# A change to a kernel

A Trainium2 kernel in raw Bass. Each change is traced through the code before it is run; then its result is given, and at the end why.

## The inputs

From the reference program:

~~~python
kernel_name = 'mk_conv_attn_hybrid_d2_conv_nhwc128_r4_824e5c'
~~~

The reference program's inputs, by name, type and shape:

~~~text
x: float32 [16, 16, 16, 32]
L0_conv_w_qkv: float32 [32, 384]
L0_conv_w_out: float32 [128, 32]
L0_conv_b_out: float32 [32]
L0_conv_g_ln: float32 [32]
L0_conv_b_ln: float32 [32]
L1_attn_Wq: float32 [32, 32]
L1_attn_Wk: float32 [32, 32]
L1_attn_Wv: float32 [32, 32]
L1_ffn_W: float32 [32, 32]
L1_ffn_V: float32 [32, 32]
L1_ffn_gamma: float32 [32]
L1_ffn_beta: float32 [32]
~~~

## The kernel

This version passes the check below. Parts that the changes do not touch are left out, as marked.

~~~python
from contextlib import ExitStack
import numpy as np
import concourse.bass as bass
from concourse import mybir
ALU = mybir.AluOpType
ACT = mybir.ActivationFunctionType
F32 = mybir.dt.float32
BF16 = mybir.dt.bfloat16
I32 = mybir.dt.int32
AX_X = mybir.AxisListType.X
P = 128
def conv_attn_rnn(nc, x, w_qkv, w_out, b_out, g_ln, b_ln, w_q, w_k, w_v, w_ffn, v_ffn, gamma, beta, out):
    B, HH, WW, C = x.shape
    T = HH * WW
    G = P // C
    R = B // G
    HALVES = T // P
    HEADS = w_out.shape[0] // C
    TW = HALVES * P
    RC = G * HALVES * C
    ATTN_SCALE = float(C) ** -0.5
# ... lines 22 to 34 stand in the diff
            return ctx.enter_context(nc.sbuf_tensor(name, shape, dt))
        def sem(name):
            return ctx.enter_context(nc.semaphore(name))
        bank = [ctx.enter_context(nc.psum_tensor(f"bank{i}", [P, 512], F32)) for i in range(8)]
        x_tok = sb("x_tok", [P, R, HALVES, G, C])
        wqkv4 = sb("wqkv4", [P, 3 * P])
        wqk4_b = sb("wqk4_b", [P, 2 * P], BF16)
        wout_sb = sb("wout_sb", [P, C])
        wout_sum = sb("wout_sum", [P, 1])
        wout_c = sb("wout_c", [P, C])
        wout_bd = sb("wout_bd", [P, HEADS, C])
        wv_t = sb("wv_t", [P, C])
# ... lines 47 to 58 left out
        vT_bd = sb("vT_bd", [P, P])
        score_bd = sb("score_bd", [P, P])
        ident = sb("ident", [P, P])
        ident_b = sb("ident_b", [P, P], BF16)
        rep_id = sb("rep_id", [C, G, C])
        negid_b = sb("negid_b", [P, P], BF16)
# ... lines 65 to 77 left out
        xnT = sb("xnT", [P, R, TW])
        xnT_b = sb("xnT_b", [P, R, TW], BF16)
        xn1 = sb("xn1", [P, R, HALVES, G, C + 1])
        xb = sb("xb", [P, R, G * HALVES, C])
        qmax_b = sb("qmax_b", [P, R, HALVES, G, HEADS], BF16)
        kmax_b = sb("kmax_b", [P, R, G], BF16)
        qshift = sb("qshift", [P, R, P], BF16)
        kshift = sb("kshift", [P, R, P], BF16)
# ... lines 86 to 90 left out
        z4 = sb("z4", [P, R, G * HALVES, HEADS * C])
        z = sb("z", [P, R, G * HALVES, C])
        zg = sb("zg", [P, R, G * HALVES, C])
        sq = sb("sq", [P, 3, R, G * HALVES, C])
        ln_sum = sb("ln_sum", [P, 3, R, G * HALVES])
        ln_mean = sb("ln_mean", [P, 3, R, G * HALVES])
        ln_ve = sb("ln_ve", [P, 3, R, G * HALVES])
        ln_rs = sb("ln_rs", [P, 3, R, G * HALVES])
        t1 = sb("t1", [P, R, G * HALVES, C])
        tc = sb("tc", [P, 2, R, G * HALVES, C])
        tn = sb("tn", [P, 2, R, HALVES, G, C])
        tnT = sb("tnT", [P, R, TW])
# ... lines 103 to 112 stand in the diff
        tn2T = sb("tn2T", [P, R, TW])
        wxT = sb("wxT", [P, R, TW])
        bn_stats = sb("bn_stats", [P, R, 6])
        bn_mv = sb("bn_mv", [P, 2])
        bn_in = sb("bn_in", [P, 2])
        bn_tot = sb("bn_tot", [P, 2])
        bn_sc = sb("bn_sc", [P, 8])
        wxn = sb("wxn", [P, STRIDE, R, CHUNKS])
        ys = sb("ys", [P, R, CHUNKS, STRIDE])
        warm = sb("warm", [P, WARM, R, CHUNKS])
        out_tok = sb("out_tok", [P, R, HALVES, G, C])
        diff = sb("diff", [P, R, CHUNKS - 1])
        worst = sb("worst", [P, 2])
        again = sb("again", [1, 1], I32)
        state = sb("state", [P, R, STRIDE])
# ... lines 128 to 135 left out
        s_rows = sem("s_rows")
# ... lines 137 to 153 left out
        s_negA = sem("s_negA")
        s_shA = sem("s_shA")
        s_qk = sem("s_qk")
        s_expA = sem("s_expA")
        s_gram = sem("s_gram")
        s_gramS = sem("s_gramS")
# ... lines 160 to 162 left out
        s_z4 = sem("s_z4")
# ... lines 164 to 169 left out
        s_tn = [sem(f"s_tn{n}") for n in range(2)]
        s_T = sem("s_T")
        s_tnT = sem("s_tnT")
        s_tnTb = sem("s_tnTb")
        s_u = sem("s_u")
        s_uT = sem("s_uT")
        s_uTb = sem("s_uTb")
        s_v1 = sem("s_v1")
        s_maxB = sem("s_maxB")
        s_redB = sem("s_redB")
        s_negB = sem("s_negB")
        s_shB = sem("s_shB")
# ... lines 182 to 187 stand in the diff
        s_wx = sem("s_wx")
        s_wxS = sem("s_wxS")
        s_bnin = sem("s_bnin")
        s_bnp = sem("s_bnp")
        s_bnve = sem("s_bnve")
# ... lines 193 to 200 stand in the diff
        s_worst = sem("s_worst")
        s_votes = sem("s_votes")
        s_flag = sem("s_flag")
        s_mm = sem("s_mm")
        s_state = sem("s_state")
        s_kept = sem("s_kept")
# ... lines 207 to 212 stand in the diff
        block = ctx.enter_context(nc.Block())
        @block.sync
        def _(sp):
            for r in range(R):
                for h in range(HALVES):
                    sp.dma_start(x_tok[:, r, h], batches(x, r, h)).then_inc(s_x[r], 16)
            sp.dma_start(wout_sb[:], w_out).then_inc(s_wout, 16)
            sp.dma_start(brow[C:C + 1, :], b_out.rearrange("(a c) -> a c", a=1)).then_inc(s_wout, 16)
            def store(time):
                for r in range(R):
                    sp.wait_ge(s_fin, time * R + r + 1)
                    for h in range(HALVES):
# ... lines 225 to 231 left out
        def _(pool):
            count = [0]
            def link(ins):
                count[0] += 1
                ins.then_inc(s_pool, 1)
# ... lines 237 to 240 left out
            link(pool.memset(ident[:], 0.0))
            select(ident[:], ALU.not_equal, 1.0, 0, [[-1, P]]).then_inc(s_ident, 1)
# ... lines 243 to 251 left out
            def gn_cast(r):
                pool.wait_ge(s_xnT, r + 1)
                pool.tensor_copy(xnT_b[:, r], xnT[:, r]).then_inc(s_xnTb, 1)
# ... lines 255 to 281 left out
            def heads(r):
                pool.wait_ge(s_z4, G * (r + 1))
                link(pool.tensor_tensor(z4[:, r, :, 0:2 * C], z4[:, r, :, 0:2 * C], z4[:, r, :, 2 * C:4 * C], ALU.add))
                pool.tensor_tensor(z[:, r], z4[:, r, :, 0:C], z4[:, r, :, C:2 * C], ALU.add).then_inc(s_z, 1)
                pool.wait_ge(s_z, r + 1)
                pool.tensor_tensor(zg[:, r], z[:, r], gln_bc[:, None, :].broadcast_to([P, 8, C]),
                                   ALU.mult).then_inc(s_zg, 1)
# ... lines 289 to 291 left out
            def cast(src, dst, ready, done, r):
                pool.wait_ge(ready, r + 1)
                pool.tensor_copy(dst[:, r], src[:, r]).then_inc(done, 1)
            def casts(r):
                cast(tnT, tnT_b, s_tnT, s_tnTb, r)
                cast(uT, uT_b, s_uT, s_uTb, r)
            for r in range(2):
                heads(r)
                power(0, r)
                power(1, r)
            heads(2)
# ... lines 303 to 305 left out
            heads(3)
# ... lines 307 to 316 left out
            pool.memset(state[:, :, 0:STRIDE - 1], 0.0).then_inc(s_kept, 1)
            with step_by_step(pool):
                with pool.Fori(0, CHUNKS) as j:
                    pool.wait_ge(s_state, (j + 1) * STRIDE + 1)
                    pool.tensor_copy(ys[:, :, bass.ds(j, 1), :], state[:, :, None, :]).then_inc(s_kept, 1)
        @block.scalar
        def _(act):
# ... lines 324 to 326 left out
            for n, w in enumerate((gamma, beta)):
                at = 3 * P + 5 * C + n
                act.dma_start(w_raw[:, at:at + 1], w.rearrange("(c a) -> c a", a=1)).then_inc(s_wraw, 16)
            act.dma_start(gln_bc[:], g_ln.partition_broadcast(P)).then_inc(s_lnp, 16)
            act.dma_start(bln_bc[:], b_ln.partition_broadcast(P)).then_inc(s_lnp, 16)
            def evac(dst, src, ready, n, done):
                act.wait_ge(ready, n)
                act.copy(dst, src).then_inc(done, 1)
            evac(wqkv4[:], bank[0][:, 0:3 * P], s_rep, 1, s_wqkv4)
            evac(small4[:], bank[1][:, 0:5 * C + 2], s_rep, 2, s_small4)
            for r in range(R):
                evac(xn1[:, r, :, :, 0:C], bank[4 + r][:, 0:256].rearrange("p (h g c) -> p h g c", h=2, g=G),
                     s_xnk, r + 1, s_xn1)
            def exp_a(r):
                for g in range(G):
                    act.wait_ge(s_qk, r * G + g + 1)
                    act.activation(eqk[:, r, g], bank[g][:], ACT.Exp).then_inc(s_expA, 1)
            def square(n, src, r):
                act.wait_ge(s_sqin[n], r + 1)
                act.activation(sq[:, n, r], src[:, r], ACT.Square).then_inc(s_sq[n], 1)
            def square_z(r):
                act.wait_ge(s_z, r + 1)
                act.activation(sq[:, 0, r], z[:, r], ACT.Square).then_inc(s_sq[0], 1)
            def gram_out(r):
                evac(gram[:, r], bank[4][0:C + 1, :], s_gram, r + 1, s_gramS)
            def project(r):
                evac(tnT[:, r], bank[5][:, 0:TW], s_T, r + 1, s_tnT)
# ... lines 354 to 359 stand in the diff
                    act.activation(probsT[:, r, g], bank[g][:, 0:3 * P], ACT.Exp).then_inc(s_expB, 1)
            def finish(r):
                evac(tn2T[:, r], bank[4][:, 0:TW], s_T2, r + 1, s_tn2T)
                evac(wxT[:, r], bank[4][:, 0:TW], s_wx, r + 1, s_wxS)
            def square_1(r):
                square(1, tc[:, 0], r)
            def square_2(r):
                square(2, tc[:, 1], r)
            exp_a(0)
            gram_out(0)
            for r in range(1, R):
                exp_a(r)
                square_z(r - 1)
                if r == R - 1:
                    project(0)
                    project(1)
                gram_out(r)
                if r < R - 1:
                    square_1(r - 1)
            square_z(3)
            square_1(2)
            exp_b(0)
# ... lines 382 to 418 stand in the diff
            def link(ins):
                count[0] += 1
                ins.then_inc(s_dve, 1)
                dve.wait_ge(s_dve, count[0])
            dve.memset(qshift[:], 0.0)
            dve.memset(kshift[:], 0.0)
            dve.memset(sshift[:], 0.0)
            dve.memset(ones_f[:], 1.0)
            dve.memset(xn1[:, :, :, :, C:], 1.0)
            dve.memset(proj[:], 0.0).then_inc(s_rows, 1)
            dve.wait_ge(s_rows, 1)
            dve.wait_ge(s_ident, 1)
            dve.tensor_copy(ident_b[:], ident[:])
            link(dve.tensor_scalar(negid_b[:], ident[:], -1.0, None, ALU.mult))
            def gn_stats_of(r):
                dve.wait_ge(s_xT, r + 1)
                link(dve.bn_stats(gn_stats[:, r], bank[4 + r][:, 0:TW]))
                link(dve.bn_aggr(gn_mv[:, r], gn_stats[:, r]))
                dve.tensor_scalar(gn_ve[:, r:r + 1], gn_mv[:, r, 1:2], EPS, None, ALU.add).then_inc(s_gnve, 1)
            def gn_apply(r):
                dve.wait_ge(s_gnrs, r + 1)
                dve.tensor_scalar(xnT[:, r], bank[4 + r][:, 0:TW], gn_mv[:, r, 0:1], gn_rs[:, r:r + 1],
# ... lines 441 to 443 left out
            dve.tensor_copy(wqk4_b[:], wqkv4[:, 0:2 * P]).then_inc(s_wqkb, 1)
# ... lines 445 to 451 left out
            def weights():
# ... lines 453 to 464 left out
                dve.wait_ge(s_small4, 1)
                dve.tensor_tensor(small_bd[:], small4[:, 0:5 * C].rearrange("p (n c) -> p n c", n=5)[:, :, None, :]
                                  .broadcast_to([P, 5, G, C]), blockmask[:, None].broadcast_to([P, 5, G, C]),
                                  ALU.mult).then_inc(s_wprep, 1)
                link(dve.tensor_reduce(bsum[C:C + 1, :], brow[C:C + 1, :], AX_X, ALU.add))
                link(dve.tensor_scalar(bsum[C:C + 1, :], bsum[C:C + 1, :], 1.0 / C, None, ALU.mult))
                link(dve.tensor_scalar(proj[C:C + 1, 0:C], brow[C:C + 1, :], bsum[C:C + 1, 0:1], None, ALU.subtract))
                link(dve.memset(proj[C:C + 1, P:P + 1], 1.0))
                dve.wait_ge(s_wpe, 2)
                dve.tensor_copy(proj[0:C, 0:P], bank[3][0:C, 0:P]).then_inc(s_wev, 1)
                dve.wait_ge(s_wpe, 3)
                dve.tensor_scalar(score_bd[:], bank[2][:, 0:P], ATTN_SCALE, None, ALU.mult)
# ... lines 477 to 483 stand in the diff
                    dve.wait_ge(s_maxA, r * G + g + 1)
                    dve.tensor_reduce(qmax_b[:, r, :, g, :],
                                      bank[g][:, 0:256].rearrange("p (h e d) -> p h e d", h=2, d=C), AX_X, ALU.max)
# ... lines 487 to 494 stand in the diff
                    dve.wait_ge(s_ctx, 2 * r + half + 1)
                    ins = dve.reciprocal(ksum_r[:, r, 2 * half:2 * half + 2], m[half][:, :, P])
                link(ins)
                for g in range(G):
                    ins = dve.scalar_tensor_tensor(
                        out=ctxo[:, r, g, 0:P], in0=m[g // 2][:, g % 2, 0:P], scalar=ksum_r[:, r, g:g + 1],
# ... lines 501 to 508 stand in the diff
                    link(dve.reciprocal(rq, o[:, :, P:P + HEADS]))
                    dve.tensor_tensor(z4[:, r].rearrange("p (h g) (e c) -> p g h e c", h=2, e=HEADS)[:, g],
                                      o[:, :, 0:P].rearrange("p h (e c) -> p h e c", e=HEADS),
                                      rq[:, :, :, None].broadcast_to([P, 2, HEADS, C]), ALU.mult).then_inc(s_z4, 1)
            def bc(t):
                return t[:, :, None].broadcast_to([P, G * HALVES, C])
            def variance(n, r):
                dve.wait_ge(s_sq[n], r + 1)
                link(dve.tensor_reduce(ln_sum[:, n, r], sq[:, n, r], AX_X, ALU.add))
                dve.tensor_scalar(ln_ve[:, n, r], ln_sum[:, n, r], 1.0 / C, EPS, ALU.mult, ALU.add).then_inc(s_ve[n], 1)
            def center(n, src, r):
                link(dve.tensor_reduce(ln_mean[:, n, r], src[:, r], AX_X, ALU.add))
                link(dve.tensor_scalar(ln_mean[:, n, r], ln_mean[:, n, r], 1.0 / C, None, ALU.mult))
                dve.tensor_tensor(tc[:, n - 1, r], src[:, r], bc(ln_mean[:, n, r]), ALU.subtract).then_inc(s_sqin[n], 1)
# ... lines 523 to 527 left out
                dve.wait_ge(s_rs[0], r + 1)
                dve.wait_ge(s_zg, r + 1)
                link(dve.tensor_tensor(zg[:, r], zg[:, r], bc(ln_rs[:, 0, r]), ALU.mult))
                dve.wait_ge(s_xb, r + 1)
                link(dve.tensor_tensor(t1[:, r], zg[:, r], xb[:, r], ALU.add))
                center(1, t1, r)
            def max_b(r):
                for g in range(G):
                    dve.wait_ge(s_maxB, r * G + g + 1)
                    dve.tensor_reduce(smax_b[:, r, 0, g:g + 1], bank[g][:, 0:P], AX_X, ALU.max)
                    dve.tensor_reduce(smax_b[:, r, 1, g:g + 1], bank[g][:, P:3 * P], AX_X, ALU.max).then_inc(s_redB, 1)
            def shift_b(r):
# ... lines 540 to 547 stand in the diff
                link(dve.tensor_tensor(t2[:, r], attn[:, r], t1[:, r], ALU.add))
                center(2, t2, r)
            def wx_stats(r):
                dve.wait_ge(s_wxS, r + 1)
                link(dve.bn_stats(bn_stats[:, r], wxT[:, r]))
            weights()
            max_a(0)
# ... lines 555 to 575 stand in the diff
            normalize(1, 2)
            max_b(1)
            variance(0, 3)
            shift_b(1)
            gain(3)
# ... lines 581 to 592 stand in the diff
            wx_stats(R - 1)
            link(dve.bn_aggr(bn_mv[:], bn_stats[:].rearrange("p r n -> p (r n)")))
            link(dve.tensor_copy(bn_in[:, 0:1], bn_mv[:, 0:1]))
            dve.scalar_tensor_tensor(out=bn_in[:, 1:2], in0=bn_mv[:, 0:1], scalar=bn_mv[:, 0:1], in1=bn_mv[:, 1:2],
                                     op0=ALU.mult, op1=ALU.add).then_inc(s_bnin, 1)
            dve.wait_ge(s_bnp, 1)
            link(dve.tensor_copy(bn_tot[:], bank[6][:, 0:2]))
            link(dve.tensor_tensor(bn_sc[:, 2:3], bn_tot[:, 0:1], bn_tot[:, 0:1], ALU.mult))
            link(dve.tensor_tensor(bn_sc[:, 3:4], bn_tot[:, 1:2], bn_sc[:, 2:3], ALU.subtract))
            dve.tensor_scalar(bn_sc[:, 0:1], bn_sc[:, 3:4], EPS, None, ALU.add).then_inc(s_bnve, 1)
            dve.wait_ge(s_bnrs, 1)
# ... lines 604 to 610 stand in the diff
                for r in range(R):
                    dve.wait_ge(s_yT, time * R + r + 1)
                    dve.tensor_tensor(
                        out_tok[:, r].rearrange("p h g c -> p (h g c)"), bank[4 + r][:, 0:TW],
                        t2[:, r].rearrange("p k c -> p (k c)"), ALU.add).then_inc(s_fin, 1)
            dve.memset(state[:, :, STRIDE - 1:], 0.0).then_inc(s_state, 1)
            residual(0)
            link(dve.tensor_tensor(diff[:], warm[:, WARM - 1, :, 1:], ys[:, :, 0:CHUNKS - 1, STRIDE - 1], ALU.subtract))
            link(dve.tensor_tensor(diff[:], diff[:], diff[:], ALU.mult))
            link(dve.tensor_reduce(worst[:, 0:1], diff[:].rearrange("p r j -> p (r j)"), AX_X, ALU.max))
            dve.tensor_scalar(worst[:, 1:2], worst[:, 0:1], AGREE ** 2, None, ALU.is_gt).then_inc(s_worst, 1)
# ... lines 622 to 627 left out
        def _(pe):
            def rows(t, g):
                return t[C * g:C * (g + 1)]
# ... lines 631 to 635 left out
            for r in range(R):
                pe.wait_ge(s_x[r], 16 * HALVES)
                for h in range(HALVES):
                    ins = pe.transpose(bank[4 + r][:, h * P:(h + 1) * P], x_tok[:, r, h].rearrange("p g c -> p (g c)"),
                                       ident[:])
                ins.then_inc(s_xT, 1)
            for r in range(R):
                pe.wait_ge(s_xnT, r + 1)
                for h in range(HALVES):
                    ins = pe.transpose(bank[4 + r][:, h * P:(h + 1) * P], xnT[:, r, h * P:(h + 1) * P], ident[:])
                ins.then_inc(s_xnk, 1)
            pe.wait_ge(s_wqkv4, 1)
            pe.transpose(bank[2][:, 0:C], wqkv4[0:C, 2 * P:3 * P], ident[0:C, 0:C]).then_inc(s_wpe, 1)
            pe.wait_ge(s_wev, 1)
            pe.wait_ge(s_wprep, 1)
            pe.matmul(bank[3][0:C, 0:P], wv_t[:], wout_bd[:].rearrange("p h c -> p (h c)"),
                      start=True, stop=True).then_inc(s_wpe, 1)
            pe.wait_ge(s_wprep, 2)
            bd = [small_bd[:, n].rearrange("p g c -> p (g c)") for n in range(5)]
            pe.matmul(bank[2][:, 0:P], bd[0], bd[1], start=True, stop=True)
            for n in range(3):
                ins = pe.transpose(bank[2][:, (n + 1) * P:(n + 2) * P], bd[2 + n], ident[:])
            ins.then_inc(s_wpe, 1)
            def max_a(r):
                if r == 0:
# ... lines 661 to 671 stand in the diff
                    pe.matmul(bank[g][:, 256:512], rows(wqk4_b, g)[:, P:2 * P], rows(xnT_b, g)[:, r, :],
                              start=True, stop=True).then_inc(s_maxA, 1)
            def neg_a(r):
                if r == 0:
# ... lines 676 to 694 stand in the diff
                    for h in range(HALVES):
                        pe.matmul(bank[g][:, h * P:(h + 1) * P], sel32[:, h * G + g, :], qshift[:, r],
                                  start=False, stop=True, skip_group_check=True)
                    for h in range(HALVES):
                        ins = pe.matmul(bank[g][:, 256 + h * P:256 + (h + 1) * P], sel4[:, g, :], kshift[:, r],
                                        start=False, stop=True, skip_group_check=True)
# ... lines 701 to 707 stand in the diff
                        ins = pe.matmul(bank[4][0:C + 1, g * P:(g + 1) * P], xn1[:, r, h, g, :],
                                        eqk[:, r, g, 256 + h * P:256 + (h + 1) * P], start=(h == 0), stop=(h == 1))
# ... lines 710 to 725 stand in the diff
                    ins.then_inc(s_out, 1)
            def turn(r):
                if r == 1:
                    pe.wait_ge(s_tnT, 1)
                if r == 2:
                    pe.wait_ge(s_ctxS, 2 * R)
                if r >= 2:
                    pe.wait_ge(s_shB, r - 1)
                pe.wait_ge(s_tn[0], r + 1)
                for h in range(HALVES):
                    ins = pe.transpose(bank[5][:, h * P:(h + 1) * P], tn[:, 0, r, h].rearrange("p g c -> p (g c)"),
                                       ident[:])
                ins.then_inc(s_T, 1)
            def project(r):
                if r:
                    pe.wait_ge(s_v1, r)
                pe.wait_ge(s_tnT, r + 1)
                pe.matmul(bank[6][:, 0:TW], score_bd[:], tnT[:, r], start=True, stop=True)
                for h in range(HALVES):
                    ins = pe.matmul(bank[6][:, 256 + h * P:256 + (h + 1) * P], tnT[:, r, h * P:(h + 1) * P],
                                    wvT_bd[:], start=True, stop=True)
                ins.then_inc(s_u, 1)
            def max_b(r):
# ... lines 749 to 754 left out
                else:
                    pe.wait_ge(s_expA, R * G)
                for h in range(HALVES):
                    for g in range(G):
                        pe.matmul(bank[g][:, h * P:h * P + (h + 1) * P], rows(uT_b, g)[:, r, h * P:(h + 1) * P],
                                  rows(tnT_b, g)[:, r, 0:(h + 1) * P], start=(h == 0), stop=True,
                                  skip_group_check=(h == 1))
                for g in range(G):
                    for h in range(HALVES):
                        ins = pe.matmul(bank[g][:, 2 * h * P:(2 * h + 1) * P], ident_b[:], mask_ts[:],
                                        start=False, stop=True, skip_group_check=True)
# ... lines 766 to 771 stand in the diff
                for g in range(G):
                    pe.wait_ge(s_redB, r * G + g + 1)
                    pe.matmul(bank[g][:, 256 * ks:256 * ks + TW - ks * P], rows(tnT, g)[:, r, ks * P:(ks + 1) * P],
                              rows(uT, g)[:, r, ks * P:TW], start=(ks == 0), stop=True,
                              skip_group_check=(ks == 1))
            def masks(r):
                for g in range(G):
                    for ks in range(HALVES):
                        pe.matmul(bank[g][:, 256 * ks:256 * ks + P], ident_b[:], mask_st[:],
                                  start=False, stop=True, skip_group_check=True)
            def shifts_b(r):
                pe.wait_ge(s_shB, r + 1)
                for g in range(G):
                    for ks in range(HALVES):
                        for qs in range(ks, HALVES):
                            at = 256 * ks + (qs - ks) * P
# ... lines 788 to 809 stand in the diff
                    pe.wait_ge(s_wxS, r)
                for h in range(HALVES):
                    ins = pe.transpose(bank[4][:, h * P:(h + 1) * P], tn[:, 1, r, h].rearrange("p g c -> p (g c)"),
                                       ident[:])
                ins.then_inc(s_T2, 1)
            def ffn(r):
                pe.wait_ge(s_tn2T, r + 1)
                pe.matmul(bank[4][:, 0:TW], wT_bd[:], tn2T[:, r], start=True, stop=True).then_inc(s_wx, 1)
# ... lines 818 to 836 stand in the diff
            turn(1)
            project(1)
# ... lines 839 to 845 stand in the diff
            masks(0)
# ... lines 847 to 905 stand in the diff
                                           ys[:, r, js].rearrange("p j m -> p (j m)"), ident[:])
                    ins.then_inc(s_yT, 1)
            back(0)
            pe.wait_ge(s_worst, 1)
            pe.matmul(bank[0][0:1, 0:1], worst[:, 1:2], ones_f[:], start=True, stop=True).then_inc(s_votes, 1)
# ... lines 911 to 919 stand in the diff
_INS = ["x", "L0_conv_w_qkv", "L0_conv_w_out", "L0_conv_b_out", "L0_conv_g_ln", "L0_conv_b_ln", "L1_attn_Wq",
        "L1_attn_Wk", "L1_attn_Wv", "L1_ffn_W", "L1_ffn_V", "L1_ffn_gamma", "L1_ffn_beta"]
def kernel(**inputs):
    import concourse.bacc as _bacc
    from concourse.bass_utils import run_bass_kernel_spmd as _run
    nc = _bacc.Bacc("TRN2", target_bir_lowering=False, num_devices=1)
    arrays, args = {}, []
    for name in _INS:
        a = np.ascontiguousarray(inputs[name])
        arrays[f"in_{name}_dram"] = a
        args.append(nc.dram_tensor(f"in_{name}_dram", a.shape, mybir.dt.from_np(a.dtype), kind="ExternalInput").ap())
    shape = np.asarray(inputs["x"]).shape
# ... lines 932 to 935 left out
~~~

## The check

Each version is built for the chip and then run in the instruction-level simulator with its race detector on. The run must end, and the outputs must be finite and agree with the reference within bounds. A version can fail by a data race, a semaphore race, a deadlock, NaN or inf, wrong values, a read of memory that it has not written, or a refusal by the build. The simulator fills memory that was never written with NaN and refuses most reads of bytes that still belong to an earlier tile.

## Change 1, to the kernel above

~~~diff
--- before.py
+++ after.py
@@ -22,13 +22,11 @@
     MASKED = -1e30
     EPS = 1e-5
     assert (P, G, R, HALVES, HEADS) == (128, 4, 4, 2, 4)
-    STRIDE = 4
+    STRIDE = 8
     CHUNKS = T // STRIDE
     WARM = 12
-    LEAD = WARM // STRIDE
+    LEAD = -(-WARM // STRIDE)
     STEPS = WARM + STRIDE
-    CHAINS = 2
-    RPC = R // CHAINS
     AGREE = 2.0 ** -20
     with ExitStack() as ctx:
         def sb(name, shape, dt=F32):
@@ -103,10 +101,11 @@
         tnT_b = sb("tnT_b", [P, R, TW], BF16)
         uT = sb("uT", [P, R, TW])
         uT_b = sb("uT_b", [P, R, TW], BF16)
-        v1 = sb("v1", [P, R, HALVES, G, C + 1])
+        v1 = sb("v1", [P, R, HALVES, G, 2 * C])
         smax_b = sb("smax_b", [P, R, HALVES, G], BF16)
         sshift = sb("sshift", [P, R, P], BF16)
         probsT = eqk[:, :, :, 0:3 * P]
+        pvT = z4[:].rearrange("p r k c -> p r (k c)")[:, :, 0:2 * TW].rearrange("p r (b t) -> p r b t", b=2)
         psum_r = sb("psum_r", [P, R, G * HALVES])
         attn = sb("attn", [P, R, G * HALVES, C])
         t2 = sb("t2", [P, R, G * HALVES, C])
@@ -182,6 +181,8 @@
         s_st = sem("s_st")
         s_expB = sem("s_expB")
         s_pv = sem("s_pv")
+        s_pvT = sem("s_pvT")
+        s_pvk = sem("s_pvk")
         s_attn = sem("s_attn")
         s_T2 = sem("s_T2")
         s_tn2T = sem("s_tn2T")
@@ -193,8 +194,8 @@
         s_bnrs = sem("s_bnrs")
         s_wxn = sem("s_wxn")
         s_zero = sem("s_zero")
-        s_pre = [sem(f"s_pre{c}") for c in range(CHAINS)]
-        s_y = [sem(f"s_y{c}") for c in range(CHAINS)]
+        s_pre = sem("s_pre")
+        s_y = sem("s_y")
         s_yT = sem("s_yT")
         s_fin = sem("s_fin")
         s_stored = sem("s_stored")
@@ -207,6 +208,9 @@
         def batches(dram, r, h):
             rows = dram.rearrange("(g r) (h q) w c -> r h (q w) g c", g=G, h=HALVES)
             return rows[r, h]
+        def place(s):
+            at = (s - WARM) // STRIDE
+            return (s - WARM) % STRIDE, at, max(0, -at)
         def step_by_step(engine):
             engine.wait_ge(s_flag, 1)
             return engine.If(engine.value_load(again[0:1, 0:1], min_val=0, max_val=P) > 0)
@@ -354,6 +358,9 @@
                 evac(uT[:, r], bank[6][:, 0:TW], s_u, r + 1, s_uT)
                 evac(v1[:, r, :, :, 0:C], bank[6][:, 256:512].rearrange("p (h g c) -> p h g c", h=2, g=G),
                      s_u, r + 1, s_v1)
+            def values_out(r):
+                for b in range(2):
+                    evac(pvT[:, r, b], bank[7][:, b * TW:(b + 1) * TW], s_pv, 2 * r + b + 1, s_pvT)
             def exp_b(r):
                 for g in range(G):
                     act.wait_ge(s_st, r * G + g + 1)
@@ -382,37 +389,38 @@
             project(2)
             square_1(3)
             exp_b(1)
+            values_out(0)
+            project(3)
             square_2(0)
-            project(3)
             exp_b(2)
+            values_out(1)
+            finish(0)
             square_2(1)
-            finish(0)
             exp_b(3)
+            values_out(2)
+            finish(1)
             square_2(2)
-            finish(1)
+            values_out(3)
+            finish(2)
             square_2(3)
-            finish(2)
             finish(3)
             for s in range(STEPS):
-                j0 = max(0, LEAD - s // STRIDE)
-                for c in range(CHAINS):
-                    rr = slice(c * RPC, (c + 1) * RPC)
-                    dst = warm[:, s, rr, j0:] if s < WARM else ys[:, rr, :, s - WARM]
-                    if s == 0:
-                        act.wait_ge(s_wxn, 1)
-                        src = wxn[:, 0, rr, 0:CHUNKS - j0]
-                    else:
-                        act.wait_ge(s_pre[c], s)
-                        src = bank[2 * c + s % 2][:, 0:RPC * CHUNKS].rearrange("p (r j) -> p r j", r=RPC)[:, :, j0:]
-                    if s == 0 and c == 0:
-                        act.wait_ge(s_rows, 2)
-                    act.activation(dst, src, ACT.Sigmoid).then_inc(s_y[c], 1)
+                m, at, j0 = place(s)
+                dst = warm[:, s, :, j0:] if s < WARM else ys[:, :, :, s - WARM]
+                if s == 0:
+                    act.wait_ge(s_rows, 2)
+                    act.wait_ge(s_wxn, 1)
+                    src = wxn[:, m, :, 0:CHUNKS - j0]
+                else:
+                    act.wait_ge(s_pre, s)
+                    src = bank[s % 2][:, 0:R * CHUNKS].rearrange("p (r j) -> p r j", r=R)[:, :, j0:]
+                act.activation(dst, src, ACT.Sigmoid).then_inc(s_y, 1)
             with step_by_step(act):
                 with act.Fori(0, CHUNKS) as j:
                     act.wait_ge(s_kept, j + 1)
                     for m in range(STRIDE):
                         act.wait_ge(s_mm, j * STRIDE + (m + 1))
-                        act.activation(state[:, :, m], bank[m][:, 0:R], ACT.Sigmoid).then_inc(s_state, 1)
+                        act.activation(state[:, :, m], bank[m % 4][:, 0:R], ACT.Sigmoid).then_inc(s_state, 1)
         @block.vector
         def _(dve):
             count = [0]
@@ -477,7 +485,8 @@
                 dve.tensor_copy(wvT_bd[:], bank[2][:, P:2 * P])
                 dve.tensor_copy(wT_bd[:], bank[2][:, 2 * P:3 * P])
                 dve.tensor_copy(vT_bd[:], bank[2][:, 3 * P:4 * P]).then_inc(s_wev, 1)
-                dve.memset(v1[:, :, :, :, C:], 1.0)
+                dve.memset(v1[:, :, :, :, C + 1:], 0.0)
+                dve.memset(v1[:, :, :, :, C:C + 1], 1.0)
                 dve.memset(warm[:, :, :, 0:LEAD], 0.0).then_inc(s_rows, 1)
             def max_a(r):
                 for g in range(G):
@@ -487,8 +496,8 @@
                     dve.tensor_reduce(kmax_b[:, r, g:g + 1], bank[g][:, 256:512], AX_X, ALU.max).then_inc(s_redA, 1)
             def shift_a(r):
                 dve.wait_ge(s_negA, r + 1)
-                dve.tensor_copy(qshift[0:32, r], bank[7][0:32, 0:P])
-                dve.tensor_copy(kshift[0:G, r], bank[7][0:G, P:2 * P]).then_inc(s_shA, 1)
+                dve.tensor_copy(qshift[0:32, r], bank[5][0:32, 384:])
+                dve.tensor_copy(kshift[0:G, r], bank[6][0:G, 384:]).then_inc(s_shA, 1)
             def contexts(r):
                 m = [bank[5 + half][:, 0:272].rearrange("p (g n) -> p g n", g=2) for half in range(2)]
                 for half in range(2):
@@ -501,8 +510,8 @@
                         in1=blockmask[:].rearrange("p h c -> p (h c)"), op0=ALU.mult, op1=ALU.mult)
                     if g % 2:
                         ins.then_inc(s_ctxS, 1)
-            def heads(r):
-                for g in range(G):
+            def heads(r, gs):
+                for g in gs:
                     dve.wait_ge(s_out, r * G + g + 1)
                     o = bank[(7, 4)[g % 2]][:, 0:264].rearrange("p (h n) -> p h n", h=2)
                     rq = qsum_r[:, r, g].rearrange("p (h e) -> p h e", h=2)
@@ -540,8 +549,8 @@
                 dve.wait_ge(s_negB, r + 1)
                 dve.tensor_copy(sshift[0:8, r], bank[5][0:8, 0:P]).then_inc(s_shB, 1)
             def attend(r):
-                dve.wait_ge(s_pv, r + 1)
-                pv = bank[7][:, 0:264].rearrange("p (k n) -> p k n", n=C + 1)
+                dve.wait_ge(s_pvk, r + 1)
+                pv = bank[7][:].rearrange("p (k n) -> p k n", n=2 * C)
                 link(dve.reciprocal(psum_r[:, r], pv[:, :, C]))
                 dve.tensor_tensor(attn[:, r], pv[:, :, 0:C], bc(psum_r[:, r]), ALU.mult).then_inc(s_attn, 1)
                 dve.wait_ge(s_attn, r + 1)
@@ -555,21 +564,22 @@
             shift_a(0)
             for r in range(R):
                 if r >= 1:
-                    heads(r - 1)
+                    heads(r - 1, (0, 1))
+                if r + 1 < R:
+                    max_a(r + 1)
+                    shift_a(r + 1)
+                if r >= 1:
+                    heads(r - 1, (2, 3))
                 if r >= 2:
                     normalize(1, r - 2)
-                if r + 1 < R:
-                    max_a(r + 1)
+                contexts(r)
                 if r >= 1:
                     variance(0, r - 1)
-                if r + 1 < R:
-                    shift_a(r + 1)
-                contexts(r)
                 if 1 <= r < R - 1:
                     gain(r - 1)
                     variance(1, r - 1)
             max_b(0)
-            heads(3)
+            heads(3, range(G))
             shift_b(0)
             gain(2)
             variance(1, 2)
@@ -581,12 +591,11 @@
             variance(1, 3)
             normalize(1, 3)
             for r in range(R):
-                attend(r)
                 if r + 2 < R:
                     max_b(r + 2)
+                    shift_b(r + 2)
+                attend(r)
                 variance(2, r)
-                if r + 2 < R:
-                    shift_b(r + 2)
                 normalize(2, r)
                 if r >= 1:
                     wx_stats(r - 1)
@@ -604,7 +613,8 @@
             link(dve.tensor_tensor(bn_sc[:, 4:5], bn_sc[:, 1:2], gam4, ALU.mult))
             link(dve.tensor_tensor(bn_sc[:, 5:6], bn_tot[:, 0:1], bn_sc[:, 4:5], ALU.mult))
             link(dve.tensor_tensor(bn_sc[:, 6:7], bet4, bn_sc[:, 5:6], ALU.subtract))
-            for m in range(STRIDE):
+            for s in range(STRIDE):
+                m = place(s)[0]
                 dve.tensor_scalar(wxn[:, m], wxT[:].rearrange("p r (j m) -> p m r j", m=STRIDE)[:, m],
                                   bn_sc[:, 4:5], bn_sc[:, 6:7], ALU.mult, ALU.add).then_inc(s_wxn, 1)
             def residual(time):
@@ -661,11 +671,11 @@
                     pe.wait_ge(s_wqkb, 1)
                     pe.wait_ge(s_small4, 1)
                     pe.wait_ge(s_wev, 3)
-                else:
-                    pe.wait_ge(s_expA, r * G)
                 pe.wait_ge(s_xnTb, r + 1)
                 for h in range(HALVES):
                     for g in range(G):
+                        if r and h == 0:
+                            pe.wait_ge(s_expA, (r - 1) * G + g + 1)
                         pe.matmul(bank[g][:, h * P:(h + 1) * P], rows(xnT_b, g)[:, r, h * P:(h + 1) * P],
                                   rows(wqk4_b, g)[:, 0:P], start=True, stop=True)
                 for g in range(G):
@@ -676,19 +686,18 @@
                     pe.wait_ge(s_xn1, R)
                     pe.wait_ge(s_const, 2)
                 pe.wait_ge(s_redA, G * (r + 1))
-                pe.matmul(bank[7][0:32, 0:P], qmax_b[:, r].rearrange("p h g e -> p (h g e)"), negid_b[:],
+                pe.matmul(bank[5][0:32, 384:], qmax_b[:, r].rearrange("p h g e -> p (h g e)"), negid_b[:],
                           start=True, stop=True)
-                pe.matmul(bank[7][0:G, P:2 * P], kmax_b[:, r], negid_b[:], start=True, stop=True).then_inc(s_negA, 1)
+                pe.matmul(bank[6][0:G, 384:], kmax_b[:, r], negid_b[:], start=True, stop=True).then_inc(s_negA, 1)
             def queries(r):
                 for g in range(G):
                     pe.wait_ge(s_redA, r * G + g + 1)
                     pe.matmul(bank[g][:, 0:256], rows(wqkv4, g)[:, 0:P], rows(xnT, g)[:, r, :],
                               start=True, stop=True)
-            def keys(r):
-                for h in range(HALVES):
-                    for g in range(G):
-                        pe.matmul(bank[g][:, 256 + h * P:256 + (h + 1) * P], rows(xnT, g)[:, r, h * P:(h + 1) * P],
-                                  rows(wqkv4, g)[:, P:2 * P], start=False, stop=True, skip_group_check=True)
+            def keys(r, h):
+                for g in range(G):
+                    pe.matmul(bank[g][:, 256 + h * P:256 + (h + 1) * P], rows(xnT, g)[:, r, h * P:(h + 1) * P],
+                              rows(wqkv4, g)[:, P:2 * P], start=False, stop=True, skip_group_check=True)
             def shifts_a(r):
                 pe.wait_ge(s_shA, r + 1)
                 for g in range(G):
@@ -701,7 +710,7 @@
                     ins.then_inc(s_qk, 1)
             def grams(r):
                 if r:
-                    pe.wait_ge(s_z4, G * r)
+                    pe.wait_ge(s_z4, G * (r - 1) + 2 if r + 1 < R else G * r)
                 for g in range(G):
                     pe.wait_ge(s_expA, r * G + g + 1)
                     for h in range(HALVES):
@@ -710,16 +719,20 @@
                 ins.then_inc(s_gram, 1)
             def contexts(r):
                 pe.wait_ge(s_gramS, r + 1)
+                if r + 1 < R:
+                    pe.wait_ge(s_shA, r + 2)
                 for g in range(G):
                     ins = pe.matmul(bank[5 + g // 2][:, 136 * (g % 2):136 * (g % 2) + P + 1],
                                     gram[:, r, g * P:(g + 1) * P], proj[:], start=True, stop=True)
                     if g % 2:
                         ins.then_inc(s_ctx, 1)
-            def outs(r):
-                for g in range(G):
+            def outs(r, gs):
+                for g in gs:
                     pe.wait_ge(s_ctxS, 2 * r + g // 2 + 1)
                     if r * G + g >= 2:
                         pe.wait_ge(s_z4, r * G + g - 1)
+                    if g == 3 and r + 2 < R:
+                        pe.wait_ge(s_gramS, r + 2)
                     for h in range(HALVES):
                         ins = pe.matmul(bank[(7, 4)[g % 2]][:, h * 132:(h + 1) * 132], eqk[:, r, g, h * P:(h + 1) * P],
                                         ctxo[:, r, g, :], start=True, stop=True)
@@ -766,6 +779,7 @@
                     ins.then_inc(s_maxB, 1)
             def neg_b(r):
                 pe.wait_ge(s_redB, G * (r + 1))
+                pe.wait_ge(s_tnT, min(r + 2, R))
                 pe.matmul(bank[5][0:8, 0:P], smax_b[:, r].rearrange("p h g -> p (h g)"), negid_b[:],
                           start=True, stop=True).then_inc(s_negB, 1)
             def scores(r, ks):
@@ -788,22 +802,26 @@
                             ins = pe.matmul(bank[g][:, at:at + P], sel8[:, qs * G + g, :], sshift[:, r],
                                             start=False, stop=True, skip_group_check=True)
                     ins.then_inc(s_st, 1)
-            def values(r):
+            def values(r, b):
                 if r:
                     pe.wait_ge(s_attn, r)
                 else:
                     pe.wait_ge(s_z4, G * R)
                 pe.wait_ge(s_v1, r + 1)
-                for g in range(G):
+                for g in (2 * b, 2 * b + 1):
                     pe.wait_ge(s_expB, r * G + g + 1)
-                    for qs in range(HALVES):
-                        k = qs * G + g
-                        o = bank[7][:, k * (C + 1):(k + 1) * (C + 1)]
-                        for ks in range(qs + 1):
-                            at = 256 * ks + (qs - ks) * P
-                            ins = pe.matmul(o, probsT[:, r, g, at:at + P], v1[:, r, ks, g, :],
-                                            start=(ks == 0), stop=(ks == qs))
+                    for ks in range(HALVES):
+                        ins = pe.matmul(bank[7][64 * (g % 2):64 * (g % 2) + 64, b * TW + ks * P:(b + 1) * TW],
+                                        v1[:, r, ks, g, :], probsT[:, r, g, 256 * ks:TW + ks * P],
+                                        start=(ks == 0), stop=(ks == 1))
                 ins.then_inc(s_pv, 1)
+            def values_back(r):
+                pe.wait_ge(s_pvT, 2 * (r + 1))
+                for h in range(HALVES):
+                    for b in range(2):
+                        ins = pe.transpose(bank[7][:, (2 * h + b) * P:(2 * h + b + 1) * P],
+                                           pvT[:, r, b, h * P:(h + 1) * P], ident[:])
+                ins.then_inc(s_pvk, 1)
             def turn_2(r):
                 pe.wait_ge(s_tn[1], r + 1)
                 if r:
@@ -818,19 +836,25 @@
             max_a(0)
             queries(0)
             neg_a(0)
-            keys(0)
+            keys(0, 0)
+            keys(0, 1)
             shifts_a(0)
             for r in range(R):
                 if r >= 1:
-                    outs(r - 1)
+                    outs(r - 1, (0, 1))
                 if r + 1 < R:
                     max_a(r + 1)
                     grams(r)
                     queries(r + 1)
                     neg_a(r + 1)
+                    outs(r - 1, (2,) if r else ())
+                    keys(r + 1, 0)
+                    outs(r - 1, (3,) if r else ())
                     contexts(r)
-                    keys(r + 1)
+                    keys(r + 1, 1)
                     shifts_a(r + 1)
+                else:
+                    outs(r - 1, (2, 3))
             turn(0)
             grams(3)
             project(0)
@@ -839,7 +863,7 @@
             pe.wait_ge(s_v1, 2)
             contexts(3)
             max_b(0)
-            outs(3)
+            outs(3, range(G))
             scores(0, 0)
             neg_b(0)
             scores(0, 1)
@@ -847,59 +871,61 @@
             shifts_b(0)
             for r in range(R):
                 if r >= 1:
-                    values(r - 1)
+                    values(r - 1, 0)
                 if r + 1 < R:
                     max_b(r + 1)
+                if r >= 1:
+                    values(r - 1, 1)
                 if r + 2 < R:
                     turn(r + 2)
                 if r >= 2:
                     turn_2(r - 2)
                 if r + 1 < R:
                     scores(r + 1, 0)
+                if r + 1 < R:
+                    neg_b(r + 1)
+                if r >= 1:
+                    values_back(r - 1)
                 if r + 2 < R:
                     project(r + 2)
                 if r >= 2:
                     ffn(r - 2)
                 if r + 1 < R:
-                    neg_b(r + 1)
                     scores(r + 1, 1)
                     masks(r + 1)
                     shifts_b(r + 1)
-            values(3)
+            values(3, 0)
+            values(3, 1)
+            values_back(3)
             for r in range(2, R):
                 turn_2(r)
                 ffn(r)
             pe.wait_ge(s_bnin, 1)
             pe.matmul(bank[6][:, 0:2], groupavg[:].rearrange("p g c -> p (g c)"), bn_in[:],
                       start=True, stop=True).then_inc(s_bnp, 1)
-            def part(c, s):
-                return bank[2 * c + s % 2][:, 0:RPC * CHUNKS].rearrange("p (r j) -> p r j", r=RPC)
-            def inputs(c, s):
-                j0 = max(0, LEAD - s // STRIDE)
+            def part(s):
+                return bank[s % 2][:, 0:R * CHUNKS].rearrange("p (r j) -> p r j", r=R)
+            def inputs(s):
+                m, at, j0 = place(s)
                 if s >= 3:
-                    pe.wait_ge(s_y[c], s - 1)
+                    pe.wait_ge(s_y, s - 1)
                 if s < STRIDE:
                     pe.wait_ge(s_wxn, s + 1)
-                at = s // STRIDE - LEAD
-                pe.matmul(part(c, s)[:, :, j0:], ident[:], wxn[:, s % STRIDE, c * RPC:(c + 1) * RPC, j0 + at:CHUNKS + at],
-                          start=True, stop=False)
-            for c in range(CHAINS):
-                inputs(c, 1)
+                pe.matmul(part(s)[:, :, j0:], ident[:], wxn[:, m, :, j0 + at:CHUNKS + at], start=True, stop=False)
+            inputs(1)
             for s in range(1, STEPS):
-                j0 = max(0, LEAD - s // STRIDE)
-                for c in range(CHAINS):
-                    pe.wait_ge(s_y[c], s)
-                    rr = slice(c * RPC, (c + 1) * RPC)
-                    src = warm[:, s - 1, rr, j0:] if s <= WARM else ys[:, rr, :, s - 1 - WARM]
-                    pe.matmul(part(c, s)[:, :, j0:], vT_bd[:], src, start=False, stop=True).then_inc(s_pre[c], 1)
-                    if s + 1 < STEPS:
-                        inputs(c, s + 1)
+                j0 = place(s)[2]
+                src = warm[:, s - 1, :, j0:] if s <= WARM else ys[:, :, :, s - 1 - WARM]
+                pe.wait_ge(s_y, s)
+                pe.matmul(part(s)[:, :, j0:], vT_bd[:], src, start=False, stop=True).then_inc(s_pre, 1)
+                if s + 1 < STEPS:
+                    inputs(s + 1)
             def back(time):
                 for r in range(R):
                     if time:
                         pe.wait_ge(s_fin, R)
                     else:
-                        pe.wait_ge(s_y[r // RPC], STEPS)
+                        pe.wait_ge(s_y, STEPS)
                     for h in range(HALVES):
                         js = slice(h * CHUNKS // 2, (h + 1) * CHUNKS // 2)
                         ins = pe.transpose(bank[4 + r][:, h * P:(h + 1) * P],
@@ -911,9 +937,9 @@
             with step_by_step(pe):
                 with pe.Fori(0, CHUNKS) as j:
                     for m in range(STRIDE):
-                        pe.matmul(bank[m][:, 0:R], ident[:], wxn[:, m, :, bass.ds(j, 1)], start=True, stop=False)
+                        pe.matmul(bank[m % 4][:, 0:R], ident[:], wxn[:, m, :, bass.ds(j, 1)], start=True, stop=False)
                         pe.wait_ge(s_state, j * STRIDE + (m + 1))
-                        pe.matmul(bank[m][:, 0:R], vT_bd[:], state[:, :, (m + STRIDE - 1) % STRIDE],
+                        pe.matmul(bank[m % 4][:, 0:R], vT_bd[:], state[:, :, (m + STRIDE - 1) % STRIDE],
                                   start=False, stop=True).then_inc(s_mm, 1)
                 pe.wait_ge(s_kept, CHUNKS + 1)
                 back(1)
~~~

### Trace

1. Hunks in order.
 - Constants: `STRIDE` 4 to 8, so `CHUNKS` is 32 and `LEAD` is 2; `CHAINS` goes.
 - Buffers: `v1` rows 33 to 64 wide; `pvT` is a view of `z4`.
 - Semaphores: `s_pvT` and `s_pvk` are new; `s_pre` and `s_y` become single.
 - `place(s)` is new.
 - Scalar: `values_out`, a new tail order, an unchained recurrence, `bank[m % 4]` in the fallback.
 - Vector: `v1` memsets; `shift_a` reads banks 5 and 6 at columns 384 up; `heads(r, gs)` is split; `attend` reads 64-wide rows; loop orders change.
 - Tensor: `max_a` waits per bank; `neg_a` moves to banks 5 and 6; `keys` and `outs` are split; new waits in `grams`, `contexts`, `outs` and `neg_b`; `values` is transposed with `values_back`; loop orders and the recurrence change.

2. Recurrence indices. `place(0)` gives m=4, at=-2, j0=2; `place(4)` gives m=0, at=-1, j0=1; `place(12)` gives m=0, at=0, j0=0; `place(19)` gives m=7, at=0. The Vector loop fills `wxn` in the order m=4,5,6,7,0,1,2,3, and `inputs(s)` waits `s_wxn` s+1 for s<8, so slice m is there. At s=4 chunk 1 reads `warm[:, 3, :, 1:]`, whose column 1 comes from the memset of `0:LEAD` (columns 0 and 1). At s=12 chunk 0 reads memset zeros. Scalar waits `s_rows` 2 first, and the PE follows through `s_y`. `inputs(s)` reuses `bank[s % 2]` after `s_y` s-1, which counts the read of step s-2. The indices hold.

3. Fallback banks. At m=4 the PE starts `bank[0]` again. Its m=3 multiply waited for `s_state` at least j*8+4, that is, the memset plus Scalar's m=0..2 of that trip, so the read of bank 0 at m=0 is complete. Closed by `pe.wait_ge(s_state, j * STRIDE + (m + 1))`.

4. Values layout. lhsT is 64 columns, output partitions 64*(g%2), a legal column tile. ks=0 writes 256 columns; ks=1 adds `probsT[256:384]` onto the last 128. Transposing block (h,b) into columns (2h+b)*128 puts group g%2 at 64-wide row 4h+2b+g%2 = 4h+g, which is the k that `attend` uses. Column C holds the ones sum; columns C+1 up are memset to 0. `pvT` overwrites `z4` only after Scalar's `square_z(3)` has waited `s_z` 4, so Pool has read all of `z4`. Values and aliasing agree.

5. Do `values(r, 1)` and the evacuation of b=0 meet in bank 7? `evac(pvT[:, r, b], ..., s_pv, 2 * r + b + 1, s_pvT)` lets Scalar read columns 0:256 once `values(r, 0)` is done. `values(r, 1)` waits only `s_attn` (or `s_z4`), `s_v1` and `s_expB`, never `s_pvT`. For r=3, `values(3, 0)` and `values(3, 1)` are adjacent on the PE, and Scalar may be reading bank 7 while the PE writes columns 256:512 on the same partitions. The Trainium skill's page on PSUM says two engines on one bank and quadrant collide even at disjoint columns. This is a possible bank conflict, late in the program; whether the run gets that far depends on the attention front, taken next.

6. `shift_a` in banks 5 and 6. `neg_a(r+1)` waits `s_redA` from the Vector `max_a(r+1)`, later in the Vector queue than `contexts(r-1)`, whose results signalled `s_ctxS`. PE `contexts(r)` then waits `s_shA` r+2, so Vector's reads of columns 384 up are finished. For r=0, `neg_a` has waited `s_xn1` R. Ordered.

7. Bank 4 between `grams` and `outs`. `grams(1)` waits `s_z4` G*0+2 = 2: head g=1 of r=0 has been read out of bank 4. It writes bank 4, `gram_out(1)` empties it, then `outs(0, (3,))` writes bank 4 for g=3, guarded by:
 `if g == 3 and r + 2 < R: pe.wait_ge(s_gramS, r + 2)`
 With r=0 that is `s_gramS` at least 2. As memory order this is right. Who gives the second increment, and what must come before it?

8. `s_gramS` rises once per `gram_out`. Scalar runs `exp_a(0)`, `gram_out(0)` (value 1), then for r=1: `exp_a(1)`, `square_z(0)`, and only afterwards `gram_out(1)` (value 2). The diff leaves this loop alone. `square_z(0)` begins with `act.wait_ge(s_z, 1)`.

9. `s_z` comes from Pool `heads(0)`: `pool.wait_ge(s_z4, G * (r + 1))`, that is, `s_z4` at least 4, before the sum that increments `s_z`. `s_z4` rises by one per g in Vector `heads`; the fourth comes from `heads(0, (2, 3))` at g=3, after `dve.wait_ge(s_out, r * G + g + 1)`, here 4. The fourth `s_out` comes from `outs(0, (3,))` on the PE.

10. The circle: PE `outs(0, (3,))` waits for `gram_out(1)`; Scalar holds `gram_out(1)` behind `square_z(0)`; that waits for Pool's `s_z` 1; Pool waits for `s_z4` 4; Vector waits for `s_out` 4; that is the stuck PE instruction. Can any link be satisfied otherwise? `s_z4` before that point has counts from g=0,1,2 only, so 3. `heads(1, ...)` comes later on Vector. `s_gramS` stands at 1, since only `gram_out(0)` is in front of `square_z(0)`. Scalar's queue is strict FIFO by the Trainium skill's page on PSUM, so `gram_out(1)` cannot pass the waiting `square_z(0)`.

11. Is the point reached? At PE r=0, `max_a(1)`, `grams(0)`, `queries(1)`, `neg_a(1)`, `keys(1)`, `contexts(0)` and `shifts_a(1)` go through with empty `outs` tuples; the Vector side has `max_a(1)` and `shift_a(1)` before `contexts(0)`. `exp_a(1)` then runs. At r=1 `outs(0, (0, 1))`, `max_a(2)`, `grams(1)`, `queries(2)`, `neg_a(2)`, `outs(0, (2,))` and `keys(2, 0)` have their signals. Then the PE stops at g=3. In the old order all four `outs(r - 1)` preceded `grams(r)`, so `s_z` never depended on `gram_out(r)`; the split created the circle.

12. Remaining places. `neg_b(1)` waits `s_tnT` 3, given by Scalar's `project(2)` from `turn(2)`, issued earlier on the PE. `values_back(0)` waits `s_pvT` 2, given after `exp_b(1)`, whose scores were issued one trip before. No second circle appears. Space: `v1` grows by 3968 bytes per partition, while `warm` shrinks by 6144.

13. Weighing: the circle of steps 7 to 10 needs no particular timing and stands in the first trips of the attention front. The bank 7 conflict of step 5 is later and is not reached. The forecast is a hang, with PE, Scalar, Pool and Vector waiting on each other at `s_gramS`, `s_z`, `s_z4` and `s_out`.

Verdict before the run: it deadlocks (chance of passing: 4 in 100).

### Result

The version deadlocked.

~~~text
DeadlockException: Deadlock detected!
simulate(): machine quiescent with 47 timeline(s) still parked — deadlock:
  core 0 I-1328: parked on SemWait { wait: SyncWait { sync_type: semaphore, id: 134, ant_name: Some("s_gramS"), wait_mode: sem_ge_imm, wait_value: Some(2), wait_reg: None }, receive_overhead_ns: 29 }
  core 0 I-193: parked on SemWait { wait: SyncWait { sync_type: semaphore, id: 138, ant_name: Some("s_z4"), wait_mode: sem_ge_imm, wait_value: Some(4), wait_reg: None }, receive_overhead_ns: 35 }
[cut]
~~~

## Trying a fix

Steps 7 to 10 found this fault. I-1328 waits for s_gramS 2, the wait before outs(0, (3,)); I-193 waits for s_z4 4, Pool's wait in heads(0). The rest is cut. Scalar's unchanged square_z/gram_out order must follow the split. Step 5's unguarded bank 7 is mended too.

~~~diff
--- before.py
+++ after.py
@@ -377,9 +377,9 @@
             for r in range(1, R):
                 exp_a(r)
+                gram_out(r)
                 square_z(r - 1)
                 if r == R - 1:
                     project(0)
                     project(1)
-                gram_out(r)
                 if r < R - 1:
                     square_1(r - 1)
@@ -809,4 +809,6 @@
                     pe.wait_ge(s_z4, G * R)
                 pe.wait_ge(s_v1, r + 1)
+                if b:
+                    pe.wait_ge(s_pvT, 2 * r + 1)
                 for g in (2 * b, 2 * b + 1):
                     pe.wait_ge(s_expB, r * G + g + 1)
~~~

gram_out(r) now needs only exp_a(r), grams(r) and the earlier heads: s_z4 2 at r=1, 6 at r=2, 12 at r=3. None needs square_z(r - 1), so both circles open. The new s_pvT wait asks for 2r+1, which Scalar gives after exp_b(r + 1), whose scores precede values(r, 1) on the PE. No buffer grows. Left-out Pool order and numerical bounds remain the risk, so a pass is likely. Chance of passing: 86 in 100.

The patched version passed the check.

The pass confirms that the loop order was the deadlock; the version was not run on a chip. It tests neither hunk alone, so the `s_pvT` wait is unproven. The patch cures the fault, giving up the first evacuation's overlap with `values(r, 1)`. At r=3 the move was not needed. Two forecast claims are false: "needs only": `grams(3)` also stands behind `turn(0)`; and "after exp_b(r + 1)": at r=3 none exists, and `values_out(3)` follows `square_2(2)`.

## Why change 1 failed

The deciding rule is the code's semaphore arithmetic together with in-order issue: the Trainium skill's PSUM page calls the ScalarE queue strict FIFO, so a later evacuation cannot pass a waiting square. Before the change no `outs` waited on `s_gramS`, and all heads of one `r` could finish before the next gram; that protected the same Scalar order. By these waits a chip would hang likewise; this was not run.

The trace in hindsight. The forecast was right, and steps 7 to 10 decided it. Step 5's bank 7 doubt is not settled by the first result, because that run stopped earlier. By the code it stands: nothing kept Scalar's read of columns 0:256 apart from the write of 256:512. The patched version orders the two with a wait on `s_pvT` for b=1, but its pass does not show that the check would have caught the conflict. Step 12's claim that no second circle appears holds for the later places it names, but is too broad. The same guard makes a second circle at r=1: `outs(1, (3,))` waits for `s_gramS` 3, and `gram_out(2)` stands behind `square_z(1)`, which needs that `outs`. The first run stopped before it, and the patch opens it too.

To carry over. When a split or reordering adds a wait on another engine's signal, list what stands before that signal in its own in-order queue, and follow each of those waits back to see whether one needs the instruction now held.
